# A change to a kernel

A Trainium2 kernel in raw Bass. Each change is traced through the code before it is run; then its result is given, and at the end why.

## The kernel

This version passes the check below. Parts that the changes do not touch are left out, as marked.

~~~python
from contextlib import ExitStack
import numpy as np
import concourse.bass as bass
from concourse import mybir
F32 = mybir.dt.float32
F32R = mybir.dt.float32r
BF16 = mybir.dt.bfloat16
ALU = mybir.AluOpType
ACT = mybir.ActivationFunctionType
AX = mybir.AxisListType
P = 128
NF4 = np.array([-1.0, -0.6961928009986877, -0.5250730514526367, -0.39491748809814453,
# ... lines 13 to 16 left out
BOUNDS = (NF4[:-1] + NF4[1:]) * np.float32(0.5)
LEVELS = len(BOUNDS)
QBLOCK = 64
EPS = 1e-5
TINY = 1.2e-38
STEEP = float(2.0 ** 64)
def level_bound(i):
    b = BOUNDS[i]
    return float(b if NF4[i + 1] > 0 else np.nextafter(b, np.float32(2.0), dtype=np.float32))
def layer_kernel(nc, x, wq, bq, wk, bk, wv, bv, w1, w2, w3, out):
    B, S, E = x.shape
    T = B * S
    KC = E // P
    H, D = 32, 16
    HID = w1.shape[0]
    NJ = -(-HID // P)
    HLAST = HID - (NJ - 1) * P
    TB = 256
    NB = T // TB
    NT = TB // P
    Q4 = 4
    TI = TB // Q4
    GI = 16
# ... lines 40 to 43 left out
    JA = 5
    J_OF = [range(JA), range(JA, NJ)]
    BLOCKS_A = JA * P * E // (P * QBLOCK)
    BLOCKS_B = (HID - JA * P) * E // (P * QBLOCK)
    BLOCKS_3 = HID * E // (P * QBLOCK)
    NA, N_B, N3 = (-(-b // NB) for b in (BLOCKS_A, BLOCKS_B, BLOCKS_3))
    NJH = max(len(js) for js in J_OF)
    QN = 2 * NA + N3
    FA, FB, F3 = NA * QBLOCK, N_B * QBLOCK, N3 * QBLOCK
    CHAINS = [(0, 2 * FA), (2 * FA, 2 * FA + F3)]
# ... lines 54 to 61 stand in the diff
    qk_d = nc.dram_tensor("qk_parts", [2, 3, E, T], BF16, kind="Internal").ap()
    v_d = nc.dram_tensor("v_feature_major", [E, T], F32, kind="Internal").ap()
    xT_d = nc.dram_tensor("x_feature_major", [E, T], F32, kind="Internal").ap()
    ctx_d = nc.dram_tensor("context_feature_major", [E, T], F32, kind="Internal").ap()
    x1_d = nc.dram_tensor("x1_feature_major", [E, T], F32, kind="Internal").ap()
    dq_d = nc.dram_tensor("dequantised", [3, HID * E], F32, kind="Internal").ap()
    def features(t, t0, n=TB):
        return t.rearrange("(c p) t -> p c t", p=P)[:, :, bass.ds(t0, n)]
    with ExitStack() as both, ExitStack() as first:
        def sb(name, shape, dt, stack=first):
            return stack.enter_context(nc.sbuf_tensor(name, shape, dt))
        def sem(name):
            return both.enter_context(nc.semaphore(name))
        def bank(name, n):
# ... lines 76 to 81 stand in the diff
        def in_part(lo, hi):
            return part[:, lo:hi].rearrange("p a e -> p (a e)")
        ctx = in_part(0, 4)[0:Q4 * D].rearrange("p (h i) -> p h i", h=H)
        y1 = in_part(4, 6).rearrange("p (c t) -> p c t", c=KC)
        ctxT = in_part(6, 8).rearrange("p (c t) -> p c t", c=KC)
# ... lines 87 to 97 stand in the diff
        x_h = sb("x_h", [P, KC, TB], F32R)
        x_l = sb("x_l", [P, KC, TB], F32R)
        qk = sb("qk", [P, 2, KC, TB], F32)
# ... lines 101 to 110 left out
        nf_raw = sb("nf_raw", [P, QN * QBLOCK], F32)
        nf_w = sb("nf_w", [P, QN * QBLOCK], F32)
        nf_acc = sb("nf_acc", [P, QN * QBLOCK], F32)
        nf_y = sb("nf_y", [P, NY, FY], F32)
# ... lines 115 to 120 left out
        second = both
        f1_h = sb("f1_h", [P, 2, KC, NJ * P], F32R, second)
        f1_l = sb("f1_l", [P, 2, KC, NJ * P], F32R, second)
        f3_h = sb("f3_h", [P, NJ, E], F32R, second)
        f3_l = sb("f3_l", [P, NJ, E], F32R, second)
        NS = 5
        stg = sb("stg", [P, NS + 1, KC, P], F32, second)
        x1 = sb("x1", [P, KC, TB], F32, second)
        x1_h = sb("x1_h", [P, KC, TB], F32R, second)
        x1_l = sb("x1_l", [P, KC, TB], F32R, second)
        silu = sb("silu", [P, 2, TB], F32, second)
        hid = silu
        hid_h = sb("hid_h", [P, NJH, TB], F32R, second)
        hid_l = sb("hid_l", [P, NJH, TB], F32R, second)
        nb_w = sb("nb_w", [P, 2 * FB], F32, second)
        rest = stg[:].rearrange("p s c k -> p (s c k)")
        nb_y = rest[:, 0:NYB * 2 * FB].rearrange("p (y f) -> p y f", y=NYB)
        nb_acc = rest[:, NYB * 2 * FB:(NYB + 1) * 2 * FB]
# ... lines 139 to 144 stand in the diff
        ve2 = sb("ve2", [P, 2], F32, second)
        rstd2 = sb("rstd2", [P, 2], F32, second)
        nmr2 = sb("nmr2", [P, 2], F32, second)
# ... lines 148 to 207 left out
        s_nst = sem("s_nst")
        s_bld = sem("s_bld")
        s_bmax = sem("s_bmax")
# ... lines 211 to 216 stand in the diff
        s_bst = sem("s_bst")
        s_stg = [sem(f"s_stg{i}") for i in range(NS + 1)]
        s_pad = sem("s_pad")
# ... lines 220 to 223 left out
        s_x1h = sem("s_x1h")
        s_x1l = sem("s_x1l")
        s_gu = sem("s_gu")
# ... lines 227 to 240 left out
        def wait(eng, s, value):
            if not (isinstance(value, int) and value <= 0):
                eng.wait_ge(s, value)
        def waits(eng, *pairs):
            for s, v in pairs:
                if not isinstance(v, int):
# ... lines 247 to 258 left out
        def iterations(eng, body, between=lambda stages: None):
            body(0, True, False, False)
            body(1, True, True, False)
            with eng.Fori(2, NB) as n:
                body(n, True, True, True)
            body(NB, False, True, True)
            body(NB + 1, False, False, True, between)
        def start_of(n, count, blocks):
            lap = count * NB - blocks
            return 0 if isinstance(n, int) and n == 0 else (n * count - lap) * QBLOCK
        def rows_view(t, lo, hi):
            return t[lo * E:hi * E].rearrange("(p f) -> p f", p=P)
        PARTS = [(rows_view(flat[w], 0, hi), rows_view(dq_d[w], 0, hi), blocks, count, col)
                 for w, hi, blocks, count, col in ((0, JA * P, BLOCKS_A, NA, 0), (1, JA * P, BLOCKS_A, NA, FA),
                                                   (2, HID, BLOCKS_3, N3, 2 * FA))]
# ... lines 274 to 279 stand in the diff
        prep = [(w, j) for j in J_OF[0] for w in range(3)]
        whole = J_OF[1][:-1]
# ... lines 282 to 289 stand in the diff
        turn = 0
        for w, j in prep:
            if j == NJ - 1:
                s = NS
            else:
                s = turn % NS
# ... lines 296 to 302 left out
        for i, s in enumerate(prep_slot):
            before = [k for k in range(i) if prep_slot[k] == s]
            prep_prev.append(before[-1] + 1 if before else 0)
        @block.sync
        def _(sp):
            def token(v):
                if not isinstance(v, int):
# ... lines 310 to 312 left out
            def places(n):
                at = [start_of(n, count, blocks) for _, _, blocks, count, _ in PARTS]
                for v in at:
                    if not isinstance(v, int):
                        sp.compute_val(v * 4)
                return at
            def load_x(n):
                t0 = token(n * TB)
                wait(sp, s_xtr, n)
                sp.dma_start(x_tok[:], xf[bass.ds(t0, TB), :].rearrange("(k p) e -> p k e", p=P)
                             ).then_inc(s_x, 16)
            def load_slice(n):
                at = places(n)
                wait(sp, s_nnorm, 2 * n)
                for w, (src, _, _, count, col) in enumerate(PARTS):
                    sp.dma_start(nf_raw[:, col:col + count * QBLOCK],
                                 src[:, bass.ds(at[w], count * QBLOCK)]).then_inc(s_nld, 16)
            def body(n, between=lambda stages: None):
                known = isinstance(n, int)
                proj, before = not known or n < NB, not known or 1 <= n <= NB
# ... lines 333 to 338 left out
                if ln:
# ... lines 340 to 342 left out
                    for q in range(Q4):
                        sp.dma_start(ctx_d.rearrange("(h d) s -> d h s", d=D)[:, :, bass.ds(tm[q], TI)],
# ... lines 345 to 349 left out
                if before:
                    t0 = [token((n - 1) * TB + q * TI) for q in range(Q4)]
                    waits(sp, (s_pv, NG * (n - 1)), (s_st_v, 16 * n))
                    for q in range(Q4):
                        sp.dma_start(v_bd[32 * q:32 * q + 32, q],
# ... lines 355 to 365 stand in the diff
                        if w != 1:
                            wait(sp, s_ndq, 2 * (n - 1) + (1 if w == 0 else 2))
                        sp.dma_start(dst[:, bass.ds(at[w], count * QBLOCK)],
                                     nf_acc[:, col:col + count * QBLOCK]).then_inc(s_nst, 16)
                if proj:
# ... lines 371 to 383 left out
                    for i, (stack, terms, s_st) in enumerate(((q_st, Q_TERMS, s_st_q), (k_st, K_TERMS, s_st_k))):
                        waits(sp, (s_st, 3 * 16 * (n + 1)), (s_score, NG * n))
                        for r, part in enumerate(terms):
                            sp.dma_start(stack[D * r:D * r + D],
                                         qk_d[i, part].rearrange("(h d) s -> d h s", d=D)[:, :, bass.ds(t0, TB)]
# ... lines 389 to 400 left out
            for i, v in enumerate((bq, bk, bv)):
                sp.dma_start(bias[:, i, :], v.rearrange("(c p) -> p c", p=P), allow_slow_non_contiguous=True
                             ).then_inc(s_bias, 16)
            for n in range(3):
                body(n)
            with sp.Fori(3, NB - 1) as n:
                body(n)
            for n in range(NB - 1, NB + 1):
                body(n)
            staged = [0]
            def stage(stages):
                lo = staged[0]
                staged[0] = hi = min(lo + stages, len(prep))
                for i in range(lo, hi):
                    w, j = prep[i]
                    wait(sp, s_ftr, prep_prev[i])
                    rows = HLAST if j == NJ - 1 else P
                    s = prep_slot[i]
                    if s == NS:
                        sp.wait_ge(s_pad, 1)
                    if w < 2:
                        view = dq_d[w].rearrange("(h e) -> h e", e=E)[j * P:j * P + rows, :]
                        sp.dma_start(stg[0:rows, s].rearrange("p c k -> p (c k)"), view).then_inc(s_stg[s], 16)
                    else:
                        view = dq_d[w].rearrange("(c p h) -> p c h", p=P, h=HID)[:, :, j * P:j * P + rows]
                        sp.dma_start(stg[:, s, :, 0:rows], view).then_inc(s_stg[s], 16)
            def known(n):
                return isinstance(n, int)
# ... lines 429 to 432 left out
            def load_x1(half, n):
                t0 = offset(n * TB)
                wait(sp, s_x1l, NB * half + n)
                sp.dma_start(x1[:], features(x1_d, t0)).then_inc(s_x1ld, 16)
            def load_slice_b(n):
# ... lines 438 to 472 stand in the diff
            load_x1(1, 1)
            store(0)
            with sp.Fori(2, NB) as n:
                load_x1(1, n)
# ... lines 477 to 481 left out
        def _(pool):
# ... lines 483 to 485 left out
            pool.memset(ones[:], 1.0).then_inc(s_const, 1)
# ... lines 487 to 489 left out
            for i in range(LEVELS):
                pool.memset(bound_b[:, i:i + 1], -level_bound(i) * STEEP).then_inc(s_const, 1)
            pool.memset(v_bd[:], 0.0).then_inc(s_const, 1)
            def body(n, proj, att, ln, between=lambda stages: None):
                if proj:
                    pool.wait_ge(s_xh, n + 1)
                    wait(pool, s_proj, 6 * n)
                    pool.tensor_tensor(x_l[:], xT[:], x_h[:].bitcast(F32), ALU.subtract).then_inc(s_xl, 1)
                    pool.wait_ge(s_nrec, n + 1)
                    wait(pool, s_ny, STEPS * n)
                    for lo, hi in CHAINS:
                        b0, b1 = lo // QBLOCK, hi // QBLOCK
                        pool.tensor_tensor(blocks_of(nf_w[:, lo:hi]), blocks_of(nf_raw[:, lo:hi]),
                                           nf_rec[:, b0:b1].unsqueeze(2).to_broadcast([P, b1 - b0, QBLOCK]),
                                           ALU.mult).then_inc(s_nnorm, 1)
                if att:
                    for i, (lo, hi) in enumerate(CHAINS):
                        if i == 0:
                            pool.wait_ge(s_nacc, STEPS * n)
                        v = blocks_of(nf_acc[:, lo:hi])
                        b0, b1 = lo // QBLOCK, hi // QBLOCK
                        pool.tensor_tensor(v, v, nf_scale[:, b0:b1].unsqueeze(2).to_broadcast([P, b1 - b0, QBLOCK]),
                                           ALU.mult).then_inc(s_ndq, 1)
                if proj:
                    wait(pool, s_ndq, 2 * n)
                    pool.tensor_tensor(nf_scale[:], nf_max[:], ones[:, 0:QN], ALU.mult).then_inc(s_nscale, 1)
                def remainders(i):
                    v = qk[:, i].rearrange("p c t -> p (c t)")
                    pool.wait_ge(s_part_h, 2 * n + i + 1)
                    pool.tensor_tensor(v, v, qk_part[:, i, 0], ALU.subtract).then_inc(s_part_r, 1)
                    pool.wait_ge(s_part_m, 2 * n + i + 1)
# ... lines 521 to 526 stand in the diff
                if proj:
                    remainders(1)
                if ln:
                    pool.wait_ge(s_ve, n - 1)
                    pool.tensor_tensor(rstd1[:], ve1[:], half_neg[:], ALU.pow).then_inc(s_rstd, 1)
                    pool.wait_ge(s_rstd, n - 1)
# ... lines 533 to 555 stand in the diff
            act.activation(ident_r[:], ident[:], ACT.Copy).then_inc(s_identr, 1)
            for i in range(3 * KC):
                act.wait_ge(s_wtr, i + 1)
                act.activation(w_h[:, i // KC, i % KC], prep_bank(i), ACT.Copy).then_inc(s_wh, 1)
            act.wait_ge(s_bias, 48)
            def body(n, proj, att, ln, between=lambda stages: None):
                def steep(lo, hi, unit):
                    for step in range(lo, hi):
# ... lines 564 to 566 left out
                        at = STEPS * unit + step
                        wait(act, s_nacc, at - NY + 1)
                        a, b = CHAINS[c]
                        act.activation(nf_y[:, step % NY, 0:b - a], nf_w[:, a:b], ACT.Identity,
                                       bias=bound_b[:, i:i + 1], scale=STEEP).then_inc(s_ny, 1)
# ... lines 572 to 576 left out
                def exp(g):
                    if att:
                        act.wait_ge(s_ssub, NG * (n - 1) + g + 1)
                        act.activation(prob[:, g * GI:(g + 1) * GI], prob[:, g * GI:(g + 1) * GI], ACT.Exp,
                                       scale=1.0 / float(np.sqrt(np.float32(D)))).then_inc(s_exp, 1)
# ... lines 582 to 591 left out
                if proj:
                    some(NY)
# ... lines 594 to 596 left out
                if proj:
# ... lines 598 to 601 left out
                    for u in range(6):
                        i, half = divmod(u, 2)
# ... lines 604 to 609 left out
                        for a in range(2):
                            c = 2 * half + a
                            dst = qk[:, i, c] if i < 2 else vT[:, c]
                            e = act.activation(dst, ps_a[:, u % 2, a * TB:a * TB + TB], ACT.Identity,
                                               bias=bias[:, i, c:c + 1])
# ... lines 615 to 629 left out
                for g in range(NG):
# ... lines 631 to 638 left out
                    if g == 1:
                        between(5)
# ... lines 641 to 647 left out
            prep_at = [0]
            def prepare(stages):
                lo = prep_at[0]
                prep_at[0] = hi = min(lo + stages, len(prep))
                for i in range(lo, hi):
                    w, j = prep[i]
                    act.wait_ge(s_ftr, i + 1)
                    src = prep_bank(i)
                    if w < 2:
                        dst, src = f1_h[:, w, :, j * P:(j + 1) * P], src.rearrange("p (c k) -> p c k", c=KC)
# ... lines 658 to 664 stand in the diff
                wait(act, s_gu, done)
                act.activation(x1_h[:], x1[:], ACT.Copy).then_inc(s_x1h, 1)
# ... lines 667 to 683 stand in the diff
                        wait(act, s_down, NT * block_n)
                    act.activation(hid_h[:, j], hid[:, j % 2], ACT.Copy).then_inc(s_hh, 1)
                for j in range(nj):
                    act.wait_ge(s_gu, done + j + 1)
                    wait(act, s_hl, done + j - 1)
                    wait(act, s_hh, done + j - 1)
                    act.activation(silu[:, j % 2], gu(j)[:, 0:TB], ACT.Silu).then_inc(s_silu, 1)
                    if j:
# ... lines 692 to 698 stand in the diff
                    if half:
                        act.wait_ge(s_nmr2, NT * n + k + 1)
                        act.activation(o_tok[:, k], o_tok[:, k], ACT.Identity,
                                       bias=nmr2[:, k:k + 1], scale=rstd2[:, k:k + 1]).then_inc(s_o, 1)
                    else:
                        act.wait_ge(s_down, NT * n + k + 1)
                        act.activation(part[:, bass.ds(NT * n + k, 1), :].rearrange("p a e -> p (a e)"),
                                       ps_c[:, k], ACT.Copy).then_inc(s_part, 1)
# ... lines 707 to 714 stand in the diff
            ffn(1, NB - 1, last=True)
        @block.tensor
        def _(pe):
# ... lines 718 to 728 left out
            def three(dst, wh, wl, rh, rl, start, stop, skip=False):
                pe.matmul(dst, wh, rh, start=start, stop=False, skip_group_check=skip)
                pe.matmul(dst, wh, rl, start=False, stop=False, skip_group_check=skip)
                return pe.matmul(dst, wl, rh, start=False, stop=stop, skip_group_check=skip)
            def body(n, proj, att, ln, between=lambda stages: None):
# ... lines 734 to 744 left out
                def project(u):
                    if not proj:
                        return
                    i, half = divmod(u, 2)
                    wait(pe, s_evac, 6 * n + u - 1)
                    for a in range(2):
                        m = 2 * half + a
# ... lines 752 to 778 left out
                between(5)
# ... lines 780 to 786 left out
                if att:
                    b = n - 1
                    pe.wait_ge(s_ld_v, 16 * Q4 * (b + 1))
                    for g in range(NG):
                        pe.wait_ge(s_probT, NG * b + g + 1)
                        wait(pe, s_ctx, NG * b + g - 1)
                        for i in range(GI):
                            at = g * GI + i
                            t = pe.matmul(ps_c[0:Q4 * D, g % 2, i * H:(i + 1) * H],
                                          v_bd[:].rearrange("p a d i -> p (a d) i")[:, :, at],
                                          probT[:, at], start=True, stop=True)
                        t.then_inc(s_pv, 1)
                between(4)
                if ln:
# ... lines 801 to 806 left out
                    between(3)
                    pe.wait_ge(s_diag, n - 1)
                    for k in range(NT):
                        t = pe.matmul(ps_t[:, 0, k * P:(k + 1) * P], ones[:], diag1[:, k], start=True, stop=True)
                    t.then_inc(s_spread, 1)
                    between(2)
                    pe.wait_ge(s_x1, n - 1)
            prep_at = [0]
            def prepare(stages):
                lo = prep_at[0]
                prep_at[0] = hi = min(lo + stages, len(prep))
                for i in range(lo, hi):
                    pe.wait_ge(s_stg[prep_slot[i]], 16 * prep_count[i])
                    if i < 4:
                        pe.wait_ge(s_evac, 6 * NB)
                    elif i < 3 * JA or i >= 3 * JA + 4:
                        pe.wait_ge(s_fl, i - 3)
                    else:
                        pe.wait_ge(s_hid, JA * NB)
                    for c in range(KC):
                        t = pe.transpose(prep_bank(i)[:, c * P:(c + 1) * P], stg[:, prep_slot[i], c], ident[:])
                    t.then_inc(s_ftr, 1)
                if hi in (3 * JA, len(prep)):
                    pe.wait_ge(s_fh, hi)
                    pe.wait_ge(s_fl, hi)
            iterations(pe, body, prepare)
            prepare(3 * JA - prep_at[0])
            def ffn(half, n):
                nj, block_n = len(J_OF[half]), NB * half + n
                done = len(J_OF[0]) * NB * half + nj * n
                pe.wait_ge(s_x1h, block_n + 1)
                pe.wait_ge(s_x1l, block_n + 1)
                for j, chunk in enumerate(J_OF[half]):
                    cols = slice(chunk * P, (chunk + 1) * P)
                    wait(pe, s_hid, done + j - 3 if j > 3 else done)
                    for w in range(2):
                        for c in range(KC):
                            t = three(gu(j)[:, w * TB:(w + 1) * TB], f1_h[:, w, c, cols], f1_l[:, w, c, cols],
                                      x1_h[:, c], x1_l[:, c], c == 0, c == KC - 1)
                    t.then_inc(s_gu, 1)
                    if not half and j == nj // 2:
                        for k in range(NT):
                            wait(pe, s_part, NT * (n - 1) + k + 1)
                            for c in range(KC):
                                for x_part in (x1_h, x1_l):
                                    pe.matmul(ps_c[:, k, c * P:(c + 1) * P], x_part[:, c, k * P:(k + 1) * P],
                                              ident_r[:], start=(c == 0 and x_part is x1_h), stop=False,
                                              skip_group_check=True)
                for k in range(NT):
                    tok = slice(k * P, (k + 1) * P)
                    if half:
                        wait(pe, s_sum, NT * (n - 1) + k + 1)
                    for j, chunk in enumerate(J_OF[half]):
                        if k == 0:
                            pe.wait_ge(s_hh, done + j + 1)
                            pe.wait_ge(s_hl, done + j + 1)
                        t = three(ps_c[:, k], hid_h[:, j, tok], hid_l[:, j, tok], f3_h[:, chunk], f3_l[:, chunk],
                                  half == 1 and j == 0, j == nj - 1, skip=not half)
                    t.then_inc(s_down, 1)
            pe.wait_ge(s_identr, 1)
            ffn(0, 0)
            with pe.Fori(1, NB) as n:
                ffn(0, n)
            prepare(len(prep))
            pe.wait_ge(s_part, NT * NB)
            ffn(1, 0)
            with pe.Fori(1, NB) as n:
                ffn(1, n)
        @block.vector
        def _(dve):
            for i in range(3 * KC):
                dve.wait_ge(s_wh, i + 1)
                dve.tensor_tensor(w_l[:, i // KC, i % KC], prep_bank(i), w_h[:, i // KC, i % KC].bitcast(F32),
                                  ALU.subtract).then_inc(s_wl, 1)
            def body(n, proj, att, ln, between=lambda stages: None):
                def scales():
                    dve.wait_ge(s_nld, 3 * 16 * (n + 1))
                    wait(dve, s_nscale, n)
                    dve.tensor_reduce(nf_max[:], blocks_of(nf_raw[:]), AX.X, ALU.max, apply_absolute_value=True
                                      ).then_inc(s_nmax, 1)
                    dve.wait_ge(s_nmax, n + 1)
                    dve.tensor_scalar(nf_den[:], nf_max[:], TINY, None, ALU.max).then_inc(s_nden, 1)
                    dve.wait_ge(s_nden, n + 1)
                    wait(dve, s_nnorm, 2 * n)
                    dve.reciprocal(nf_rec[:], nf_den[:]).then_inc(s_nrec, 1)
                def lift(lo, hi, unit):
                    for step in range(lo, hi):
                        i, c = divmod(step, 2)
                        at = STEPS * unit + step
                        a, b = CHAINS[c]
                        y, acc = nf_y[:, step % NY, 0:b - a], nf_acc[:, a:b]
                        if step == 0:
                            wait(dve, s_nst, 3 * 16 * unit)
                        dve.wait_ge(s_ny, at + 1)
                        if i == 0:
                            dve.tensor_scalar(acc, y, float(NF4[1]), float(NF4[0]), ALU.min, ALU.max
                                              ).then_inc(s_nacc, 1)
                        else:
                            dve.wait_ge(s_nacc, at - 1)
                            dve.scalar_tensor_tensor(out=acc, in0=y, scalar=float(NF4[i + 1]), in1=acc,
# ... lines 907 to 916 left out
                def wide(t, g):
                    return part_of(t, g).unsqueeze(2).to_broadcast([P, GI, H])
                def biggest(g):
                    dve.wait_ge(s_score, NG * b + g + 1)
                    dve.tensor_reduce(part_of(smax, g), scores_of(g), AX.X, ALU.max).then_inc(s_smax, 1)
                def scores_of(g):
                    return ps_s[:, g % 2].rearrange("p (i t) -> p i t", t=H)
                def shift(g):
                    dve.wait_ge(s_smax, NG * b + g + 1)
                    dve.tensor_tensor(part_of(prob, g), scores_of(g), wide(smax, g), ALU.subtract
                                      ).then_inc(s_ssub, 1)
                def total(g):
                    dve.wait_ge(s_exp, NG * b + g + 1)
                    dve.tensor_reduce(part_of(ssum, g), part_of(prob, g), AX.X, ALU.add).then_inc(s_ssum, 1)
                def invert(g):
                    dve.wait_ge(s_ssum, NG * b + g + 1)
                    dve.reciprocal(part_of(srec, g), part_of(ssum, g)).then_inc(s_srec, 1)
                def normalise(g):
                    dve.wait_ge(s_srec, NG * b + g + 1)
                    dve.tensor_tensor(part_of(prob, g), part_of(prob, g), wide(srec, g), ALU.mult
# ... lines 937 to 960 left out
                between(5)
                if ln:
                    dve.wait_ge(s_mean, n - 1)
                    dve.tensor_tensor(y1[:], y1[:], ps_t[:, 0, 0:TB].unsqueeze(1).to_broadcast([P, KC, TB]),
                                      ALU.subtract).then_inc(s_cen, 1)
                some(8)
                between(4)
# ... lines 968 to 971 left out
                between(5)
                if ln:
                    dve.wait_ge(s_spread, n - 1)
                    dve.tensor_tensor(y1[:], y1[:], ps_t[:, 0, 0:TB].unsqueeze(1).to_broadcast([P, KC, TB]),
                                      ALU.mult).then_inc(s_x1, 1)
                some(STEPS)
            prep_at = [0]
            def prepare(stages):
                lo = prep_at[0]
                prep_at[0] = hi = min(lo + stages, len(prep))
                for i in range(lo, hi):
                    w, j = prep[i]
                    dve.wait_ge(s_fh, i + 1)
                    src = prep_bank(i)
                    if w < 2:
                        at = (slice(None), w, slice(None), slice(j * P, (j + 1) * P))
                        hi, lo = f1_h[at], f1_l[at]
                        src = src.rearrange("p (c k) -> p c k", c=KC)
# ... lines 990 to 1036 stand in the diff
                                      ).then_inc(s_hid, 1)
# ... lines 1038 to 1046 stand in the diff
                for k in range(NT):
                    at = NT * n + k + 1
                    dve.wait_ge(s_down, NT * NB + at)
                    wait(dve, s_out[k], 16 * n)
                    dve.tensor_tensor(o_tok[:, k], ps_c[:, k],
                                      part[:, bass.ds(NT * n + k, 1), :].rearrange("p a e -> p (a e)"), ALU.add
                                      ).then_inc(s_sum, 1)
                    dve.wait_ge(s_sum, at)
                    dve.bn_stats(st6[:, k], o_tok[:, k]).then_inc(s_bn, 1)
                    hold(dve, s_bn, at)
                    dve.bn_aggr(mv[:, k], st6[:, k]).then_inc(s_mv, 1)
                    dve.wait_ge(s_mv, at)
                    dve.tensor_scalar(ve2[:, k:k + 1], mv[:, k, 1:2], EPS, None, ALU.add).then_inc(s_ve2, 1)
                    dve.wait_ge(s_rstd2, at)
                    wait(dve, s_o, at - NT)
# ... lines 1062 to 1074 stand in the diff
                ffn(1, n)
            ffn(1, NB - 1, last=True)
_INS = ["L0_attn_hidden_states", "L0_attn_wq", "L0_attn_bq", "L0_attn_wk", "L0_attn_bk", "L0_attn_wv",
# ... lines 1078 to 1092 left out
~~~

## The check

Each version is built for the chip and then run in the instruction-level simulator with its race detector on. The run must end, and the outputs must be finite and agree with the reference within bounds. A version can fail by a data race, a semaphore race, a deadlock, NaN or inf, wrong values, a read of memory that it has not written, or a refusal by the build. The simulator fills memory that was never written with NaN and refuses most reads of bytes that still belong to an earlier tile.

## Change 1, to the kernel above

~~~diff
--- before.py
+++ after.py
@@ -54,8 +54,9 @@
     FY = max(2 * FA, F3)
     STEPS = 2 * LEVELS
     LATE = 4
+    FIRST_B = (10, 2, 3)
     N_CONST = 4
-    NY, NYB = 5, 3
+    NY, NYF, NYB = 5, 2, 3
     xf = x.rearrange("b s e -> (b s) e")
     of = out.rearrange("b s e -> (b s) e")
     flat = [w.rearrange("a b -> (a b)") for w in (w1, w2, w3)]
@@ -76,6 +77,7 @@
             return both.enter_context(nc.psum_tensor(name, [P, n, 512], F32))
         ident = sb("ident", [P, P], F32, both)
         ident_r = sb("ident_r", [P, P], F32R, both)
+        ones = sb("ones", [P, P], F32, both)
         half_neg = sb("half_neg", [P, NT], F32, both)
         bound_b = sb("bound_b", [P, LEVELS], F32, both)
         part = sb("part", [P, T // P, E], F32, both)
@@ -87,11 +89,13 @@
         diag1 = in_part(8, 9)[:, 0:NT * P].rearrange("p (k m) -> p k m", k=NT)
         ve1 = in_part(9, 10)[:, 0:NT]
         rstd1 = in_part(9, 10)[:, NT:2 * NT]
-        ones = in_part(9, 10)[:, P:2 * P]
         mean_w = in_part(9, 10)[:, 2 * P:3 * P]
         vT = in_part(10, 12).rearrange("p (c t) -> p c t", c=KC)
         x_tok = part[:, 12:14]
         xT = in_part(14, 16).rearrange("p (c t) -> p c t", c=KC)
+        first_b = in_part(10, 16)
+        fb_w, fb_acc = first_b[:, 0:2 * FB], first_b[:, 2 * FB:4 * FB]
+        fb_y = first_b[:, 4 * FB:(4 + 2 * NYF) * FB].rearrange("p (y f) -> p y f", y=NYF)
         w_h = sb("w_h", [P, 3, KC, E], F32R)
         w_l = sb("w_l", [P, 3, KC, E], F32R)
         bias = sb("bias", [P, 3, KC], F32)
@@ -139,6 +143,7 @@
         o_tok = rest[:, 0:NT * E].rearrange("p (k e) -> p k e", k=NT)
         nb_max = sb("nb_max", [P, 2 * N_B], F32, second)
         nb_den = sb("nb_den", [P, 2 * N_B], F32, second)
+        nb_scale = sb("nb_scale", [P, 2 * N_B], F32, second)
         nb_rec = sb("nb_rec", [P, 2 * N_B], F32, second)
         st6 = sb("st6", [P, 2, 6], F32, second)
         mv = sb("mv", [P, 2, 2], F32, second)
@@ -211,6 +216,7 @@
         s_bden = sem("s_bden")
         s_brec = sem("s_brec")
         s_bnorm = sem("s_bnorm")
+        s_bscale = sem("s_bscale")
         s_by = sem("s_by")
         s_bacc = sem("s_bacc")
         s_bdq = sem("s_bdq")
@@ -274,6 +280,8 @@
         PARTS_B = [(rows_view(flat[w], JA * P, HID), rows_view(dq_d[w], JA * P, HID), w * FB) for w in range(2)]
         def blocks_of(t):
             return t.rearrange("p (b k) -> p b k", k=QBLOCK)
+        def slice_buffers(n):
+            return (fb_w, fb_acc, fb_y, NYF) if isinstance(n, int) and n == 0 else (nb_w[:], nb_acc, nb_y, NYB)
         def gu(j):
             return (ps_a, ps_s)[(j // 2) % 2][:, j % 2]
         block = both.enter_context(nc.Block())
@@ -282,8 +290,6 @@
         prep += [(2, j) for j in whole] + [(w, j) for j in whole for w in range(2)]
         for w in range(3):
             prep.insert(3 * JA + 4 + 4 * w, (2 - w, NJ - 1))
-        EARLY = NYB * 2 * FB // (KC * P)
-        assert 3 * JA % NS == 0
         prep_slot = []
         prep_count = []
         used = [0] * (NS + 1)
@@ -355,11 +361,11 @@
                                      v_d.rearrange("(t d) s -> t d s", d=D)[:, :, bass.ds(t0[q], TI)]
                                      ).then_inc(s_ld_v, 16)
                 if ln:
-                    between(5)
                     waits(sp, (s_var, m), (s_st_ctx, 16 * Q4 * (m + 1)))
                     sp.dma_start(ctxT[:], features(ctx_d, tm[0])).then_inc(s_ld_ln, 16)
                     wait(sp, s_st_x1, 16 * m)
                     sp.dma_start(y1[:], features(xT_d, tm[0])).then_inc(s_ld_ln, 16)
+                    between(5)
                 if before:
                     at = places(n - 1)
                     for w, (_, dst, _, count, col) in enumerate(PARTS):
@@ -438,35 +444,33 @@
                 at = offset(start_of(n, N_B, BLOCKS_B))
                 wait(sp, s_by, LEVELS * n)
                 for src, _, col in PARTS_B:
-                    sp.dma_start(nb_w[:, col:col + FB], src[:, bass.ds(at, FB)]).then_inc(s_bld, 16)
+                    sp.dma_start(slice_buffers(n)[0][:, col:col + FB], src[:, bass.ds(at, FB)]).then_inc(s_bld, 16)
             def store_slice(n):
                 at = offset(start_of(n, N_B, BLOCKS_B))
                 wait(sp, s_bdq, n + 1)
                 for _, dst, col in PARTS_B:
-                    sp.dma_start(dst[:, bass.ds(at, FB)], nb_acc[:, col:col + FB]).then_inc(s_bst, 16)
+                    sp.dma_start(dst[:, bass.ds(at, FB)], slice_buffers(n)[1][:, col:col + FB]).then_inc(s_bst, 16)
             def store(n):
                 for k in range(NT):
                     t0 = offset(n * TB + k * P)
                     wait(sp, s_o, NT * n + k + 1)
                     sp.dma_start(of[bass.ds(t0, P), :], o_tok[:, k]).then_inc(s_out[k], 16)
             attention_over(sp)
+            load_slice_b(0)
             stage(NS)
             load_x1(0, 0)
-            load_slice_b(0)
             body(NB + 1, stage)
             stage(3 * JA - staged[0])
+            load_slice_b(1)
+            store_slice(0)
             body(NB + 2)
             phase_1_over(sp)
             load_x1(0, 1)
-            load_slice_b(1)
-            store_slice(0)
-            with sp.Fori(2, NB) as n:
-                load_x1(0, n)
-                load_slice_b(n)
-                store_slice(n - 1)
+            with sp.Fori(1, NB - 1) as n:
+                load_x1(0, n + 1)
+                load_slice_b(n + 1)
+                store_slice(n)
             load_x1(1, 0)
-            sp.wait_ge(s_bacc, LEVELS * NB)
-            stage(min(EARLY, NS))
             store_slice(NB - 1)
             sp.wait_ge(s_bst, 2 * 16 * NB)
             stage(len(prep))
@@ -521,6 +525,7 @@
                     pool.tensor_tensor(qk_part[:, i, 2], v, qk_part[:, i, 1], ALU.subtract).then_inc(s_part_l, 1)
                 if proj:
                     remainders(0)
+                between(0)
                 if ln:
                     pool.wait_ge(s_ld_ln, 32 * (n - 1))
                     pool.tensor_tensor(y1[:], y1[:], ctxT[:], ALU.add).then_inc(s_y, 1)
@@ -533,23 +538,41 @@
                     pool.tensor_tensor(diag1[:], ident[:].unsqueeze(1).to_broadcast([P, NT, P]),
                                        rstd1[:].unsqueeze(2).to_broadcast([P, NT, P]), ALU.mult
                                        ).then_inc(s_diag, 1)
-            iterations(pool, body)
-            def slice_b(n):
+            def normalise_b(n):
                 pool.wait_ge(s_brec, n + 1)
-                v = blocks_of(nb_w[:])
+                v = blocks_of(slice_buffers(n)[0])
                 pool.tensor_tensor(v, v, nb_rec[:].unsqueeze(2).to_broadcast([P, 2 * N_B, QBLOCK]), ALU.mult
                                    ).then_inc(s_bnorm, 1)
+                wait(pool, s_bdq, n)
+                pool.tensor_tensor(nb_scale[:], nb_max[:], ones[:, 0:2 * N_B], ALU.mult).then_inc(s_bscale, 1)
+            def dequantise_b(n):
+                pool.wait_ge(s_bscale, n + 1)
                 pool.wait_ge(s_bacc, LEVELS * (n + 1))
-                v = blocks_of(nb_acc[:])
-                pool.tensor_tensor(v, v, nb_max[:].unsqueeze(2).to_broadcast([P, 2 * N_B, QBLOCK]), ALU.mult
+                v = blocks_of(slice_buffers(n)[1])
+                pool.tensor_tensor(v, v, nb_scale[:].unsqueeze(2).to_broadcast([P, 2 * N_B, QBLOCK]), ALU.mult
                                    ).then_inc(s_bdq, 1)
-            with pool.Fori(0, NB) as n:
-                slice_b(n)
-            with pool.Fori(0, NB) as n:
+            def split(half, n):
+                before = len(J_OF[0]) * NB * half + len(J_OF[half]) * (n + 1)
+                pool.wait_ge(s_x1h, NB * half + n + 2)
+                wait(pool, s_gu, before)
+                pool.tensor_tensor(x1_l[:], x1[:], x1_h[:].bitcast(F32), ALU.subtract).then_inc(s_x1l, 1)
+            def rstd(n):
                 for k in range(NT):
                     pool.wait_ge(s_ve2, NT * n + k + 1)
                     pool.tensor_tensor(rstd2[:, k:k + 1], ve2[:, k:k + 1], half_neg[:, 0:1], ALU.pow
                                        ).then_inc(s_rstd2, 1)
+            iterations(pool, body, lambda stages: normalise_b(0))
+            dequantise_b(0)
+            split(0, -1)
+            with pool.Fori(0, NB - 1) as n:
+                normalise_b(n + 1)
+                split(0, n)
+                dequantise_b(n + 1)
+            split(0, NB - 1)
+            with pool.Fori(0, NB - 1) as n:
+                split(1, n)
+                rstd(n)
+            rstd(NB - 1)
         @block.scalar
         def _(act):
             act.wait_ge(s_const, N_CONST + 1 + LEVELS)
@@ -658,7 +681,24 @@
                     else:
                         dst = f3_h[:, j]
                     act.activation(dst, src, ACT.Copy).then_inc(s_fh, 1)
-            iterations(act, body, prepare)
+            step_b = [0]
+            def steep_b(steps, n):
+                w, _, y, ring = slice_buffers(n)
+                for i in range(step_b[0], min(step_b[0] + steps, LEVELS)):
+                    if i == 0:
+                        act.wait_ge(s_bnorm, n + 1)
+                    wait(act, s_bacc, LEVELS * n + i - ring + 1)
+                    act.activation(y[:, i % ring], w, ACT.Identity,
+                                   bias=bound_b[:, i:i + 1], scale=STEEP).then_inc(s_by, 1)
+                step_b[0] = min(step_b[0] + steps, LEVELS)
+            def between(stages):
+                prepare(stages)
+                steep_b(FIRST_B[0] + NYF, 0)
+            iterations(act, body, between)
+            prepare(4)
+            steep_b(FIRST_B[1], 0)
+            prepare(5)
+            steep_b(LEVELS, 0)
             prepare(3 * JA - prep_at[0])
             def split(block_n, done):
                 act.wait_ge(s_x1ld, 16 * (block_n + 1))
@@ -667,17 +707,10 @@
             def ffn(half, n, last=False):
                 nj, block_n = len(J_OF[half]), NB * half + n
                 done = len(J_OF[0]) * NB * half + nj * n
-                level = [0]
+                step_b[0] = 0
                 def some(k):
-                    if half:
-                        return
-                    for i in range(level[0], min(level[0] + k, LEVELS)):
-                        if i == 0:
-                            act.wait_ge(s_bnorm, n + 1)
-                        wait(act, s_bacc, LEVELS * n + i - NYB + 1)
-                        act.activation(nb_y[:, i % NYB], nb_w[:], ACT.Identity,
-                                       bias=bound_b[:, i:i + 1], scale=STEEP).then_inc(s_by, 1)
-                    level[0] = min(level[0] + k, LEVELS)
+                    if not half and not last:
+                        steep_b(k, n + 1)
                 def high(j):
                     act.wait_ge(s_hid, done + j + 1)
                     if j == 0:
@@ -692,7 +725,7 @@
                         high(j - 1)
                         some(2)
                 high(nj - 1)
-                if not last:
+                if not (half and last):
                     split(block_n + 1, done + nj)
                 some(LEVELS)
                 for k in range(NT):
@@ -707,8 +740,9 @@
             split(0, 0)
             phase_1_over(act)
             ffn(0, 0)
-            with act.Fori(1, NB) as n:
+            with act.Fori(1, NB - 1) as n:
                 ffn(0, n)
+            ffn(0, NB - 1, last=True)
             prepare(len(prep))
             with act.Fori(0, NB - 1) as n:
                 ffn(1, n)
@@ -990,47 +1024,51 @@
                     else:
                         hi, lo = f3_h[:, j], f3_l[:, j]
                     dve.tensor_tensor(lo, src, hi.bitcast(F32), ALU.subtract).then_inc(s_fl, 1)
-            iterations(dve, body, prepare)
+            def scales_b(n):
+                dve.wait_ge(s_bld, 2 * 16 * (n + 1))
+                wait(dve, s_bscale, n)
+                dve.tensor_reduce(nb_max[:], blocks_of(slice_buffers(n)[0]), AX.X, ALU.max,
+                                  apply_absolute_value=True).then_inc(s_bmax, 1)
+                dve.wait_ge(s_bmax, n + 1)
+                dve.tensor_scalar(nb_den[:], nb_max[:], TINY, None, ALU.max).then_inc(s_bden, 1)
+                dve.wait_ge(s_bden, n + 1)
+                dve.reciprocal(nb_rec[:], nb_den[:]).then_inc(s_brec, 1)
+            step_b = [0]
+            def lift_b(steps, n):
+                _, acc, y, ring = slice_buffers(n)
+                for i in range(step_b[0], min(step_b[0] + steps, LEVELS)):
+                    if i == 0:
+                        wait(dve, s_bst, 2 * 16 * n)
+                    dve.wait_ge(s_by, LEVELS * n + i + 1)
+                    if i == 0:
+                        dve.tensor_scalar(acc, y[:, 0], float(NF4[1]), float(NF4[0]), ALU.min, ALU.max
+                                          ).then_inc(s_bacc, 1)
+                    else:
+                        dve.wait_ge(s_bacc, LEVELS * n + i)
+                        dve.scalar_tensor_tensor(out=acc, in0=y[:, i % ring], scalar=float(NF4[i + 1]), in1=acc,
+                                                 op0=ALU.min, op1=ALU.max).then_inc(s_bacc, 1)
+                step_b[0] = min(step_b[0] + steps, LEVELS)
+            turns = iter(FIRST_B)
+            def between(stages):
+                if stages and prep_at[0] == 0:
+                    scales_b(0)
+                prepare(stages)
+                lift_b(next(turns), 0)
+            iterations(dve, body, between)
             prepare(3 * JA - prep_at[0])
-            def split(block_n, done):
-                dve.wait_ge(s_x1h, block_n + 1)
-                wait(dve, s_gu, done)
-                dve.tensor_tensor(x1_l[:], x1[:], x1_h[:].bitcast(F32), ALU.subtract).then_inc(s_x1l, 1)
             def ffn(half, n, last=False):
                 nj, block_n = len(J_OF[half]), NB * half + n
                 done = len(J_OF[0]) * NB * half + nj * n
-                level = [0]
+                step_b[0] = 0
                 def some(k):
-                    if half:
-                        return
-                    for i in range(level[0], min(level[0] + k, LEVELS)):
-                        if i == 0:
-                            wait(dve, s_bst, 2 * 16 * n)
-                        dve.wait_ge(s_by, LEVELS * n + i + 1)
-                        y = nb_y[:, i % NYB]
-                        if i == 0:
-                            dve.tensor_scalar(nb_acc[:], y, float(NF4[1]), float(NF4[0]), ALU.min, ALU.max
-                                              ).then_inc(s_bacc, 1)
-                        else:
-                            dve.wait_ge(s_bacc, LEVELS * n + i)
-                            dve.scalar_tensor_tensor(out=nb_acc[:], in0=y, scalar=float(NF4[i + 1]), in1=nb_acc[:],
-                                                     op0=ALU.min, op1=ALU.max).then_inc(s_bacc, 1)
-                    level[0] = min(level[0] + k, LEVELS)
+                    if not half and not last:
+                        lift_b(k, n + 1)
                 def low(j):
                     dve.wait_ge(s_hh, done + j + 1)
                     dve.tensor_tensor(hid_l[:, j], hid[:, j % 2], hid_h[:, j].bitcast(F32), ALU.subtract
                                       ).then_inc(s_hl, 1)
-                def scales_b():
-                    dve.wait_ge(s_bld, 2 * 16 * (n + 1))
-                    wait(dve, s_bdq, n)
-                    dve.tensor_reduce(nb_max[:], blocks_of(nb_w[:]), AX.X, ALU.max, apply_absolute_value=True
-                                      ).then_inc(s_bmax, 1)
-                    dve.wait_ge(s_bmax, n + 1)
-                    dve.tensor_scalar(nb_den[:], nb_max[:], TINY, None, ALU.max).then_inc(s_bden, 1)
-                    dve.wait_ge(s_bden, n + 1)
-                    dve.reciprocal(nb_rec[:], nb_den[:]).then_inc(s_brec, 1)
-                if not half:
-                    scales_b()
+                if not half and not last:
+                    scales_b(n + 1)
                 for j in range(nj):
                     dve.wait_ge(s_silu, done + j + 1)
                     dve.tensor_tensor(hid[:, j % 2], silu[:, j % 2], gu(j)[:, TB:2 * TB], ALU.mult
@@ -1038,9 +1076,10 @@
                     if j:
                         low(j - 1)
                         some(2)
+                    if j == 1 and last and not half:
+                        dve.wait_ge(s_bst, 2 * 16 * NB)
+                        dve.memset(stg[:, NS], 0.0).then_inc(s_pad, 1)
                 low(nj - 1)
-                if not last:
-                    split(block_n + 1, done + nj)
                 some(LEVELS)
                 if not half:
                     return
@@ -1062,13 +1101,10 @@
                     dve.scalar_tensor_tensor(out=nmr2[:, k:k + 1], in0=mv[:, k, 0:1], scalar=-1.0,
                                              in1=rstd2[:, k:k + 1], op0=ALU.mult, op1=ALU.mult
                                              ).then_inc(s_nmr2, 1)
-            split(0, 0)
             ffn(0, 0)
-            with dve.Fori(1, NB) as n:
+            with dve.Fori(1, NB - 1) as n:
                 ffn(0, n)
-            prepare(EARLY)
-            dve.wait_ge(s_bst, 2 * 16 * NB)
-            dve.memset(stg[:, NS], 0.0).then_inc(s_pad, 1)
+            ffn(0, NB - 1, last=True)
             prepare(len(prep))
             ffn(1, 0)
             with dve.Fori(1, NB - 1) as n:
~~~

### Trace

1. Hunks in order.
- Constants: `FIRST_B = (10, 2, 3)`, `NYF = 2`.
- `ones` leaves row 9 of `part` for its own [P, P] tensor.
- `fb_w`, `fb_acc`, `fb_y` alias rows 10..15 of `part`, over `vT`, `x_tok`, `xT`.
- `nb_scale` and `s_bscale` are new. `slice_buffers` picks the fb set for int 0. `EARLY` goes.
- SP: `between(5)` moves behind the ln loads; slice 0 loads first, slice 1 and store 0 come before `body(NB + 2)`; loops shift by one.
- Pool: a `between(0)`, `normalise_b`, `dequantise_b`, and `split` moved from DVE; new loops.
- ACT: `steep_b` runs slice 0 beside `prepare`, then slice n+1 inside `ffn(0, n)`.
- DVE: `scales_b`, `lift_b` likewise; the pad memset moves into the last `ffn(0)`.

2. Do the fb views fit? `part` has T/P rows and `in_part(14, 16)` needs 16, so take T = 2048, NB = 8, E = 512 (KC = 4). HID is not printed. HID = 1376 would give NJ = 11, BLOCKS_B = 46, N_B = 6, FB = 384. The old `stg` view needs (NYB+1)*2*FB = 8*FB <= 6*512 = 3072, and the fb views need (4 + 2*NYF)*FB = 8*FB <= 6*512. The same bound, kept by passing code, so they fit.

3. Slice 0 in the attention tail: can it deadlock? DVE's printed calls are between(5), between(4), between(5): 14 stages and exactly three `next(turns)`. PE's 5+4+3+2 also makes 14. A fourth DVE call in lines left out would exhaust the iterator, but the sums speak against one. Lifts 10+2+3 = 15 = LEVELS.

4. First turn. SP loads slice 0, s_bld = 32. DVE `scales_b(0)` gives s_brec = 1. Pool `between(0)` runs `normalise_b(0)`, s_bnorm = 1, then s_bscale = 1. ACT does prepare(5), then levels 0..11; level 11 waits for s_bacc >= 11-2+1 = 10, and DVE lifts 10. PE stage i = 4 waits for s_fl >= 1, given by DVE before the lift. No cycle.

5. Second turn. DVE waits for s_mean, PE for y, Pool for s_ld_ln; SP now issues these loads before its second `stage`, so they do not depend on s_ftr. PE between(4) takes i = 5..8 with s_fl >= 5 at most, available. ACT prepare(4) gives s_fh = 9; DVE reaches s_fl = 9 and lifts levels 10, 11, whose s_by is 12. ACT levels 12, 13 wait for s_bacc 11, 12.

6. Third turn. PE between(3) needs s_fl up to 8, then waits for s_diag. The ve step lies in lines left out between DVE's between(4) and between(5), before DVE can block. PE sends s_spread, then i = 12, 13 with s_fl up to 10, which DVE produces inside its own between(5). ACT prepare(5) reaches 14. ACT level 14 waits for s_bacc 13; DVE lift of level 12 needs s_by 13. All meet. SP then passes s_by >= 15 for slice 1 and s_bdq >= 1 for store 0; nothing printed upstream waits on `body(NB + 2)`.

7. Are rows 10..15 free? With FB = 384 the DMA writes only 768 floats: row 10 and half of row 11, all `vT`. Its store was waited for in `body(NB)` by `(s_st_v, 16 * n)` with n = NB, so this write is ordered. `fb_acc` covers the rest of `vT` and row 12 (`x_tok`); `fb_y` covers rows 13..15 (`x_tok`, `xT`). Compute readers of `xT` such as `x_l` finish before the last projection, hence before the attention chain. The remaining reader is the DMA storing `xT` to `xT_d`. No printed line waits for its own semaphore; it is left undecided here. ACT inherits SP's earlier waits through s_bld, s_brec and s_bnorm.

8. Release of those rows: ACT writes part rows 2n, 2n+1 in `ffn(0, n)`, reaching row 10 at n = 5. In `ffn(0, 0)` DVE's level 0 of slice 1 waits for s_bst >= 32, and ACT's level 3 waits for s_bacc >= 15+3-2 = 16. So ACT is past store 0 long before. `ones` no longer lies under row 9, so Pool's scale copy still reads 1.0 after ACT overwrites it; the memset stays under s_const.

9. Does `nb_max` survive? `normalise_b(n)` copies it after `wait(pool, s_bdq, n)`; `scales_b(n)` waits for s_bscale >= n before overwriting it. But the reciprocal rewrites `nb_rec`, read by Pool's previous multiply, and there is no s_bnorm wait there. The load behind s_bld >= 32(n+1) waited for s_by >= 15n, and ACT's levels waited for s_bnorm >= n. That transitive chain holds for n = 1 too. `dequantise_b` waits for s_bscale >= n+1 before reading `nb_scale`.

10. Steady loop, n = 3: SP loads x1 block 4 when s_x1l >= 4, slice 4 when s_by >= 60, stores slice 3 when s_bdq >= 4. DVE `scales_b(4)` waits for s_bld 160; Pool `normalise_b(4)` waits for s_brec 5, then `split(0, 3)` for s_x1h 5 and s_gu 20, then `dequantise_b(4)` for s_bacc 75. ACT's split waits for s_x1ld 80 and precedes `some(LEVELS)`; no wait closes a loop.

11. Split counts: s_x1l gets 1 from `split(0, -1)`, 7 in the loop, 1 from `split(0, NB - 1)`, 7 in half 1: 16 = 2*NB. ACT's s_x1h is 1 + 8 + 7 = 16, since `not (half and last)` lets the last `ffn(0)` split. In half 1, n = 0: Pool waits for s_x1h 10 and s_gu 46 = 40+6. PE's transposing matmuls on `x1_l` precede the last s_gu of the block in program order. Pool operands are all SBUF, legal.

12. End of half 0: `load_x1(1, 0)` waits for s_x1l >= 8, given by `split(0, 6)`; `store_slice(7)` waits for s_bdq 8, given right after by `dequantise_b(7)`. DVE's pad memset waits for s_bst 256, after the last read of `nb_acc`. SP stages further only after the same 256, so the `stg` slots under `nb_y` and `nb_acc` are free. s_pad = 1 before slot NS loads.

13. Overlapping slices: slice 0 covers blocks 0..5, slice 1 blocks 4..9, both writing `dq_d`. Store 1 follows s_bdq 2, which follows lifts that waited for s_bst 32, so these DRAM writes are ordered, and the values agree.

14. Weighing: no printed line yields a fault. The riskiest new access is slice 0 over `vT`, `x_tok` and `xT`; its DMA part is closed by `(s_st_v, 16 * n)` in `body(NB)`. What stays open is the `xT` store against `fb_y`, a data race if nothing orders the two. The forecast is a pass, with that race as second choice.

Verdict before the run: it passes the check (chance of passing: 77 in 100).

### Result

The version passed the check.

## Why change 1 passed

A near version failed with a data race:

~~~text
RaceCondition: Single-core race (core 0)
READ(nb_scale) without proper synchronization with prior op WRITE(nb_scale) which is Pool instruction #136, but this READ is only synchronized with Pool instructions through #135.
Prior Instruction I-839 :  PL TensorTensor wait:S[s_bdq]>=R[Pool_tmp_836] out=[dt.float32@nb_scale_set:[[12, 128], [1, 12]]] in=[dt.float32@nb_max_set:[[12, 128], [1, 12]], dt.float32@ones_set:[[128, 128], [1, 12]]] op=AluOpType.mult  update:S[s_bscale]++1
[cut]
~~~

From that version to this one:

~~~diff
--- before.py
+++ after.py
@@ -547,4 +547,5 @@
                 pool.tensor_tensor(nb_scale[:], nb_max[:], ones[:, 0:2 * N_B], ALU.mult).then_inc(s_bscale, 1)
             def dequantise_b(n):
+                pool.wait_ge(s_bscale, n + 1)
                 pool.wait_ge(s_bacc, LEVELS * (n + 1))
                 v = blocks_of(slice_buffers(n)[1])
~~~

The easiest place to break is the new `nb_scale`. Pool writes it last in `normalise_b(n)`, then reads it in `dequantise_b(n)`. Without `pool.wait_ge(s_bscale, n + 1)`, the read is guarded only by `pool.wait_ge(s_bacc, LEVELS * (n + 1))`. That count runs back through DVE's lifts, `s_by`, and ACT's wait for `s_bnorm`, which is incremented by the multiply just before the `nb_scale` copy. In the loop, nothing in that chain follows the copy itself, nor do the waits of `split` on `s_x1h` and `s_gu`, since `scales_b(n)` waits only for `s_bscale` n.

The near version's message shows this: WRITE(nb_scale) is Pool #136, updating `s_bscale`, and the read is synchronized only through #135, likely the `s_bnorm` multiply. The reader is likely the `dequantise_b` multiply, since the message does not print it. The added wait is the only line that differs.

The rule comes from the message: program order on Pool is not accepted as ordering. The Trainium skill's GPSIMD page asks for a semaphore wait where a different core wrote the partitions. The printed write and the read of `nb_scale[:]` in the code both cover 128 partitions, so core and partition match here, and harm on a chip from this pair is doubtful (not run).

The trace in hindsight. The forecast was right. Step 9 closed the deciding access in one sentence, "waits for s_bscale >= n+1 before reading", without saying why `s_bacc` alone would not do. Step 14 then ranked the fb views as riskiest.

The message's [12, 128] pattern confirms N_B = 6 and FB = 384. With step 2's NB = 8 and E = 512, that bounds HID so that J_OF[1] has 6 chunks, hence 40+6 = 46 in step 11. The exact HID of 1376, and with it step 13's block 4, stays a guess.

Steps 3, 6 and 7 leaned on lines left out. The pass settles, for the simulator, the open race of `fb_y` against the store of `xT`, and the doubt about a fourth DVE turn.

To carry over. When a change adds a Pool copy that a later Pool instruction reads, follow the reader's existing waits back to their increments. If they stop at the instruction before the copy, a wait that covers the copy, such as one on its own semaphore, or an explicit drain is needed.
